# A change to a kernel

A Trainium2 kernel in raw Bass. Each change is traced through the code before it is run; then its result is given, and at the end why.

## The inputs

From the reference program:

~~~python
kernel_name = 'mk_macaron_d1_jaxref_r4_28c420'
~~~

The reference program's inputs, by name, type and shape:

~~~text
L0_attn_x: float32 [1, 4096, 256]
L0_attn_Wk: float32 [256, 256]
L0_attn_Wq: float32 [256, 256]
L0_attn_Wv: float32 [256, 256]
L0_attn_Wo: float32 [256, 256]
L0_attn_bo: float32 [256]
L0_attn_kln_g: float32 [16]
L0_attn_kln_b: float32 [16]
L0_attn_qln_g: float32 [16]
L0_attn_qln_b: float32 [16]
L0_ffn_base_W: float32 [256, 256]
L0_ffn_base_b: float32 [256]
L0_ffn_shared_A: float32 [16, 256]
L0_ffn_shared_B: float32 [256, 16]
L0_ffn_routed_A: float32 [6, 16, 256]
L0_ffn_routed_B: float32 [6, 256, 16]
L0_ffn_router_W: float32 [6, 256]
L0_ffn_router_b: float32 [6]
~~~

## The kernel

This version passes the check below. Parts that the changes do not touch are left out, as marked.

~~~python
import concourse.bass as bass
from concourse import mybir
from contextlib import ExitStack
import math
F32 = mybir.dt.float32
F16 = mybir.dt.float16
BF16 = mybir.dt.bfloat16
I32 = mybir.dt.int32
ALU = mybir.AluOpType
ACTF = mybir.ActivationFunctionType
AX = mybir.AxisListType
T, D = 4096, 256
P = 128
NT = T // P
NH, HS = 16, 16
NE, R = 6, 16
NR = (NE + 1) * R
NA = NR + NE
EPS = 1e-5
CH = 512
NC = T // CH
TC = CH // P
GH = 4
# ... lines 24 to 33 left out
RING = 5
XS = 4
ACC, SIDE = 6, 7
START_BANKS = (7, 5, 4, 3)
NW = 7
# ... lines 39 to 61 left out
UNITS, BATCHES = attention_units()
# ... lines 63 to 83 left out
def prepare(c):
    for k in range(3):
        yield 1.7, "moments1", (c, k)
    for a in range(2):
        yield 0.8, "scale1", (c, a)
# ... lines 89 to 94 stand in the diff
        if n > tiles[0]:
            yield 0.7, "squares", n - 1
        yield 0.3, "square", n
    yield 1.8, "value", (c, 0)
# ... lines 99 to 107 left out
    for stage in ("turnout", "projout"):
# ... lines 109 to 112 left out
def spread(items, first, last):
    items = list(items)
    total = sum(w for w, _, _ in items)
    at, steps = 0.0, {}
    for w, stage, n in items:
        steps.setdefault(first + int(at / total * max(last - first, 1)), []).append((stage, n))
# ... lines 119 to 133 stand in the diff
        for s in steps:
            yield from s.get(k, [])
def schedule():
    yield from startup()
    for stage, n in together(prepare(0), front(0, 0, 1)):
# ... lines 139 to 183 left out
        for stage, n in side[u]:
# ... lines 185 to 195 left out
    for _, stage, n in tail(NC - 1):
        yield stage, n
ORDER = list(schedule())
def general_order(c):
    if c == 0:
        yield from startup()
    else:
        for _, stage, n in front(0, 0, c):
# ... lines 204 to 211 stand in the diff
    if stage == "turnin0":
        return n <= 3
    if stage in ("turn1", "value"):
# ... lines 215 to 219 left out
    def up(self):
        self.n += 1
        return self.sem, 1
    def at(self):
        return self.sem, self.n
class Pass:
    def __init__(self, name, semaphore, order, banks, scalar, x, x_in):
        def s(q):
            return semaphore(f"{name}_{q}")
# ... lines 229 to 235 stand in the diff
        self.sq_ok, self.ss_ok, self.norm_ok, self.high_ok, self.low_ok = (s(q) for q in ("sq_ok", "ss_ok", "norm_ok", "high_ok", "low_ok"))
# ... lines 237 to 250 stand in the diff
def heads(t_):
    return t_.rearrange("p (h c) -> p h c", c=HS)
def build(nc, ap, out, always_general=False):
    ctx = ExitStack()
    with ctx:
        def sb(name, shape, dt=F32):
            return ctx.enter_context(nc.sbuf_tensor(name, shape, dt))
        def semaphore(name):
# ... lines 259 to 264 stand in the diff
        vf = sb("vf", [P, NT, NH, VL])
        ring = sb("ring", [P, RING * 2 * CH])
# ... lines 267 to 273 stand in the diff
        mx = ring[:, GEN0 + 2 * NH:GEN0 + 3 * NH]
        mh = ring[:, GEN0 + 3 * NH:GEN0 + 4 * NH].bitcast(F16)
# ... lines 276 to 285 stand in the diff
        oT = sb("oT", [P, CH])
        att = sb("att", [P, TC, D])
        ones = oT[0:2, 0:CH // 2].bitcast(F16)
        zeros = att[0:2 * NH, :, :].rearrange("p n d -> p (n d)").bitcast(F16)
        ident = sb("ident", [P, P])
        identh = sb("identh", [P, P], F16)
        idents = (ident, identh)
# ... lines 293 to 305 stand in the diff
        gain_rows = sb("gain_rows", [1, 4, HS])
        absg = sb("absg", [P, 4])
        size = sb("size", [P, 2])
        expo = sb("expo", [P, 2], I32)
# ... lines 310 to 316 left out
        lg, ex, fr, fp, rank = ([sb(f"{q}{f}", [P, TC, NE]) for f in range(2)] for q in ("lg", "ex", "fr", "fp", "rank"))
# ... lines 318 to 321 left out
        ss = sb("ss", [P, TC, 2 * NH])
# ... lines 323 to 325 left out
        ps = ctx.enter_context(nc.psum_tensor("ps", [P, 8 * CH], F32))
        def bank(b, n=1):
            return ps[:, b * CH:(b + n) * CH]
# ... lines 329 to 336 stand in the diff
            "gen_in", "gen_mm", "gen_max", "gen_tr", "gen_copy", "gen_out"))
        s_ok, exp_ok, mask_ok, pv, acc_read, bo_ok = (semaphore(q) for q in ("s_ok", "exp_ok", "mask_ok", "pv", "acc_read", "bo_ok"))
        def x_main(c):
            return x_all[:, c % XS, :, :]
        main = Pass("m", semaphore, ORDER, START_BANKS, on_scalar, x_main, lambda c: (x_in[c], 16))
        gen = Pass("g", semaphore, [q for c in range(NC) for q in general_order(c)], (SIDE,), lambda *_: False, lambda c: xg,
# ... lines 343 to 349 stand in the diff
        block = ctx.enter_context(nc.Block())
# ... lines 351 to 357 stand in the diff
            if n >= 1:
                e.wait_ge(K.ss_ok, n)
            if n >= TC and n % TC == 0:
                e.wait_ge(K.high_ok, n)
                e.wait_ge(K.low_ok, n)
            e.wait_ge(*K.done["qk", n])
            e.tensor_tensor(sq[:, :], qn[:, n % TC, :], qn[:, n % TC, :], ALU.mult).then_inc(K.sq_ok, 1)
        def low(e, K, c, b):
            k = TC * c + BLOCKS.index(b)
            e.wait_ge(K.high_ok, k + 1)
            e.tensor_tensor(split[:, 1, b, :], qT[k % 2][:, :], split[:, 0, b, :], ALU.subtract).then_inc(K.low_ok, 1)
        def weight_blocks(k):
# ... lines 370 to 392 stand in the diff
            n0 = c * TC + 2 * a
            return vf[:, n0:n0 + 2, :, 0:HS], bank(b).rearrange("p (n h c) -> p n h c", n=2, c=HS)
        @block.sync
        def _(sp):
            def load_x(c):
                sp.dma_start(x_main(c), x_v[:, c * TC:(c + 1) * TC, :]).then_inc(x_in[c], 16)
            def write_parts(K, c, b):
                k, t = TC * c + BLOCKS.index(b), slice(c * CH, (c + 1) * CH)
                sp.wait_ge(K.low_ok, k + 1)
                sp.dma_start(parts_d[:, b // 2, b % 2 * P:(b % 2 + 1) * P, t].rearrange("s p t -> p s t"), split[:, :, b, :]).then_inc(K.parts_out[b], 16)
                if b >= 2:
                    sp.wait_ge(K.parts_out[b], 16 * (c + 1))
                    rows = parts_d[:, 1, b % 2 * P:(b % 2 + 1) * P, t].rearrange("s (p e d) t -> s e d p t", p=4, e=2)
# ... lines 406 to 408 left out
            def fetch(K, c, g):
# ... lines 410 to 413 left out
                rows = parts_d[:, 0, g * GH * HS:(g + 1) * GH * HS, t].rearrange("s (p e d) t -> s e d p t", p=2, e=2)
                shifts = shift_d[:, g * GH:(g + 1) * GH, t].rearrange("s (p e) t -> e s p t", e=2)
                for e in range(2):
                    for i, s in enumerate(PARTS[0]):
                        sp.dma_start(queries[HR * e + HS * i:HR * e + HS * (i + 1), 2 * g:2 * g + 2, :], rows[s, e]).then_inc(K.q_in[g], 16)
                    sp.dma_start(queries[HR * e + SH:HR * e + SH + 2, 2 * g:2 * g + 2, :], shifts[e]).then_inc(K.q_in[g], 16)
            half = lambda w: w.rearrange("(b p) e -> p b e", p=P)
            load_x(0)
            sp.dma_start(raw_a[0:R, :], ap["shared_A"]).then_inc(W_IN[0], 16)
            sp.dma_start(raw_a[R:NR, :], ap["routed_A"].rearrange("e r d -> (e r) d")).then_inc(W_IN[0], 16)
# ... lines 424 to 436 stand in the diff
                sp.dma_start(keys[HR * e + SH:HR * e + SH + 2, :, :].rearrange("r p (k t) -> r (p k) t", t=CH),
# ... lines 438 to 443 stand in the diff
            value = sp.value_load(flag[0:1, 0:1], min_val=0, max_val=1)
            with sp.If(value == 0):
                sp.wait_ge(shift_in, 32)
                sp.wait_ge(ones_in, 32)
                for c in range(NC):
                    if c >= 1:
                        sp.wait_ge(gen_max, GEN_AT[TC * c])
# ... lines 451 to 480 left out
        def _(pool):
            def select(o, k, pattern, cm, op, fill):
                pool.memset(o, 0.0).then_inc(const, 1)
                pool.wait_ge(const, 2 * k + 1)
                pool.affine_select(out=o, in_=o, compare_op=op, fill=fill, base=0, pattern=pattern,
                                   channel_multiplier=cm).then_inc(const, 1)
            select(ident[:, :], 0, [[-1, P]], 1, ALU.not_equal, 1.0)
            select(identh[:, :], 1, [[-1, P]], 1, ALU.not_equal, 1.0)
# ... lines 489 to 494 stand in the diff
            pool.memset(att[:, :, :], 0.0).then_inc(const, 1)
            pool.memset(vf[:, :, :, HS:HS + 1], 1.0).then_inc(const, 1)
            for stage, n in ORDER:
# ... lines 498 to 509 left out
                elif stage == "mask":
                    tiles = probs[:, n % RING, :].rearrange("p (k t) -> p k t", t=P)
                    pool.wait_ge(exp_ok, n + 1)
                    for part in UNITS[n][3]:
                        m = pool.affine_select(out=tiles[:, part, :], in_=tiles[:, part, :], compare_op=ALU.is_ge, fill=0.0, base=0,
                                               pattern=[[0, len(range(8)[part])], [1, P]], channel_multiplier=-1)
                    m.then_inc(mask_ok, 1)
        @block.scalar
        def _(act):
            half = lambda w: w.rearrange("(b p) r -> p b r", p=P)
            for i, name in enumerate(["qln_g", "qln_b", "kln_g", "kln_b"]):
                act.dma_start(gain_rows[:, i, :], ap[name].rearrange("(a n) -> a n", a=1)).then_inc(rows_in, 16)
# ... lines 522 to 538 stand in the diff
                        act.wait_ge(pv, BATCH_OF[u - RING] + 1)
                    act.wait_ge(s_ok, u + 1)
                    act.activation(probs[:, u % RING, :], bank(2 * (u % SLOTS), 2), ACTF.Exp, bias=0.0, scale=1.0).then_inc(exp_ok, 1)
        @block.vector
        def _(dve):
            def rsqrt_seed(own, y, v, z):
                dve.wait_ge(*own.at())
                dve.tensor_scalar(z.bitcast(I32), v.bitcast(I32), 1, None, ALU.logical_shift_right).then_inc(*own.up())
# ... lines 547 to 576 left out
            def scale(K, ln, c, a):
# ... lines 578 to 582 left out
            def move(K, stage, n):
                dst, src = moved(stage, n, K.bank[stage, n])
                if stage == "value":
# ... lines 586 to 598 stand in the diff
                per_tile = lambda i: r[:, i, :].unsqueeze(2).broadcast_to([P, TC, NE])
                other = e_.unsqueeze(2).broadcast_to([P, TC, NE, NE])
                each = e_.unsqueeze(3).broadcast_to([P, TC, NE, NE])
                coef = [LN2 ** i / math.factorial(i) for i in range(10)]
                dve.wait_ge(*own.at())
                if k == 0:
                    dve.tensor_reduce(r[:, 0, :].unsqueeze(2), l, AX.X, ALU.max).then_inc(*own.up())
                    dve.wait_ge(*own.at())
                    dve.tensor_tensor(l, l, per_tile(0), ALU.subtract).then_inc(*own.up())
# ... lines 608 to 641 left out
                else:
                    dve.tensor_reduce(r[:, 2, :].unsqueeze(2), rank_, AX.X, ALU.add).then_inc(*own.up())
                    dve.wait_ge(*own.at())
                    dve.scalar_tensor_tensor(out=r[:, 3, :], in0=r[:, 1, :], scalar=1e-6, in1=r[:, 2, :], op0=ALU.mult, op1=ALU.add).then_inc(*own.up())
                    dve.wait_ge(*own.at())
                    dve.reciprocal(r[:, 3, :], r[:, 3, :]).then_inc(*own.up())
                    if c >= 1:
                        dve.wait_ge(K.hw_ok[f], 2 * c)
                    dve.wait_ge(*own.at())
                    dve.tensor_tensor(wt[f][:, :, 1:NE + 1], rank_, per_tile(3), ALU.mult).then_inc(K.wt_ok[f], 1)
# ... lines 652 to 670 stand in the diff
            def roots(K, c, k):
# ... lines 672 to 678 stand in the diff
            def norm(K, n):
                q = heads(qn[:, n % TC, :])
                dve.wait_ge(K.sq_ok, n + 1)
                dve.wait_ge(*K.own.at())
                dve.tensor_tensor(q, q, inv[:, n % TC, :].unsqueeze(2).broadcast_to([P, 2 * NH, HS]), ALU.mult).then_inc(K.norm_ok, 1)
            def turn_heads(K, c, b):
# ... lines 685 to 690 left out
                dve.wait_ge(K.ready, K.use["heads", (c, b)])
                g = 2 * (b // 2)
                dve.tensor_scalar(q, bank(K.bank["heads", (c, b)]), scaled[:, g:g + 1], scaled[:, g + 1:g + 2], ALU.mult, ALU.add).then_inc(K.read, 1)
                if c >= 1:
                    dve.wait_ge(K.parts_out[b], 16 * c)
# ... lines 696 to 710 stand in the diff
                    inner(K, int(stage[-1]), n)
                elif stage in ("route0", "route1"):
                    route(K, int(stage[-1]), *n)
                elif stage in ("outer0", "outer1"):
# ... lines 715 to 720 left out
                    norm(K, n)
                elif stage == "heads":
# ... lines 723 to 729 stand in the diff
                                         op0=ALU.mult, op1=ALU.add).then_inc(*own.up())
                dve.wait_ge(*own.at())
                dve.tensor_scalar(size[:, :], size[:, :], 1e-18, 1e18, ALU.max, ALU.min).then_inc(*own.up())
                dve.wait_ge(*own.at())
                dve.tensor_scalar(expo[:, :], size[:, :].bitcast(I32), 23, None, ALU.logical_shift_right).then_inc(*own.up())
# ... lines 735 to 737 left out
                dve.tensor_tensor(size[:, 0:1], size[:, 1:2], size[:, 0:1], ALU.subtract).then_inc(*own.up())
                dve.wait_ge(*own.at())
                dve.tensor_scalar(expo[:, 0:1], size[:, 0:1], 0.5, 127.0, ALU.mult, ALU.add).then_inc(*own.up())
                dve.wait_ge(*own.at())
                dve.tensor_scalar(expo[:, 1:2], expo[:, 0:1], -1.0, 254.0, ALU.mult, ALU.add).then_inc(*own.up())
                dve.wait_ge(*own.at())
                dve.tensor_scalar(size[:, :].bitcast(I32), expo[:, :], 23, None, ALU.logical_shift_left).then_inc(*own.up())
                dve.wait_ge(*own.at())
                for i in range(4):
                    dve.scalar_tensor_tensor(out=scaled[:, i:i + 1], in0=gains[:, i:i + 1], scalar=SCALE, in1=size[:, i // 2:i // 2 + 1],
# ... lines 748 to 753 stand in the diff
            dve.tensor_tensor(gain_rows[:, :, :], gain_rows[:, :, :], gain_rows[:, :, :], ALU.mult).then_inc(*own.up())
            dve.wait_ge(*own.at())
            dve.tensor_reduce(bound[:, 4:8].unsqueeze(2), gain_rows[:, :, :], AX.X, ALU.add).then_inc(*own.up())
            bv = bound[:, :].rearrange("p (k b c) -> p k b c", k=4, c=2)
            dve.wait_ge(bnd_root, 1)
            dve.scalar_tensor_tensor(out=bound[:, 12:14], in0=bv[:, 0, :, 0], scalar=float(HS) ** 0.5, in1=bv[:, 2, :, 1],
                                     op0=ALU.mult, op1=ALU.add).then_inc(*own.up())
            dve.wait_ge(*own.at())
            dve.tensor_tensor(bound[:, 14:15], bound[:, 12:13], bound[:, 13:14], ALU.mult).then_inc(*own.up())
            dve.wait_ge(*own.at())
            dve.tensor_scalar(bound[:, 15:16], bound[:, 14:15], SCALE * SCALE, -1.0 if always_general else SAFE, ALU.mult, ALU.is_le).then_inc(*own.up())
            dve.wait_ge(*own.at())
            dve.tensor_copy(flag[:, :], bound[:, 15:16]).then_inc(*own.up())
            dve.memset(bank(ACC), 0.0).then_inc(zeroed, 1)
            dve.wait_ge(*own.at())
            value = dve.value_load(flag[0:1, 0:1], min_val=0, max_val=1)
            with dve.If(value == 0):
# ... lines 771 to 779 stand in the diff
                        if stage == "weigh0":
                            weigh(dve, gen, 0, n)
                        elif stage == "heads":
                            low(dve, gen, *n)
                    for n in range(TC * c, TC * (c + 1)):
                        dve.wait_ge(*gen.own.at())
                        for i, (h, k, j0) in enumerate(GEN[n]):
                            dve.wait_ge(gen_mm, GEN_AT[n] + i + 1)
                            dve.tensor_reduce(mx2[:, h, k:k + 1], bank(0, 4)[:, 0:min(4 * CH, (n + 1) * P - j0)], AX.X, ALU.max).then_inc(gen_max, 1)
# ... lines 789 to 809 left out
            for stage, n in ORDER:
# ... lines 811 to 817 left out
                elif stage == "divide":
                    g = n % NG
                    tiles = bank(main.bank["divide", n]).rearrange("p (n q c) -> p n q c", n=TC, q=GH)
                    dve.wait_ge(main.ready, main.use["divide", n])
                    dve.reciprocal(den[:, :, :], tiles[:, :, :, HS]).then_inc(*main.own.up())
                    dve.wait_ge(*main.own.at())
                    dve.tensor_tensor(att[:, :, g * GH * HS:(g + 1) * GH * HS].rearrange("p n (q c) -> p n q c", q=GH), tiles[:, :, :, 0:HS],
                                      den[:, :, :].unsqueeze(3).broadcast_to([P, TC, GH, HS]), ALU.mult).then_inc(main.read, 1)
                elif stage == "projout":
                    c, a = n
# ... lines 828 to 834 stand in the diff
                return pe.matmul(o, lhsT, rhs, start=start, stop=stop, skip_group_check=True)
            def side_bank(K, key):
# ... lines 837 to 849 stand in the diff
                b = side_bank(K, key)
                pe.wait_ge(const, NCONST)
# ... lines 852 to 855 left out
                m.then_inc(K.ready, 1)
            def inner(K, f, c):
                key = (f"inner{f}", c)
                b = side_bank(K, key)
                pe.wait_ge(K.w_ok, 1)
                for a in range(2):
# ... lines 862 to 868 stand in the diff
                b = side_bank(K, key)
                pe.wait_ge(K.hw_ok[f], 2 * (c + 1))
                for i in range(TC):
                    m = pe.transpose(b[0:NR + 1, i * P:(i + 1) * P], h4[f][:, i, :], ident[:, :])
                m.then_inc(K.ready, 1)
            def outer(K, f, c, a):
# ... lines 875 to 897 stand in the diff
                pe.wait_ge(K.w_ok, 6)
                for i in range(2):
# ... lines 900 to 906 stand in the diff
                pe.wait_ge(K.norm_ok, TC * (c + 1))
                for i in range(TC):
                    m = pe.transpose(o[:, i * P:(i + 1) * P], qn[:, i, b * P:(b + 1) * P], ident[:, :])
                m.then_inc(K.ready, 1)
# ... lines 911 to 916 stand in the diff
                    turn(K, 1, *n)
                elif stage == "inner0":
# ... lines 919 to 961 left out
            def scores(u):
                c, g, blocks, _ = UNITS[u]
# ... lines 964 to 979 left out
            def values(b):
                c, g, units, masked, first, last = BATCHES[b]
# ... lines 982 to 992 left out
                blocks = sorted([(q0, h % GH, h, j, w, u, bk, col) for u in units for h, j, q0, w, bk, col in UNITS[u][2]])
# ... lines 994 to 998 left out
            for stage, n in ORDER:
# ... lines 1000 to 1010 left out
                elif stage == "turnout":
                    c, a = n
                    b = side_bank(main, (stage, n))
                    pe.wait_ge(*main.done["divide", NG * c + NG - 1])
# ... lines 1015 to 1017 left out
                    m.then_inc(main.ready, 1)
                elif stage == "projout":
                    c, a = n
                    b = side_bank(main, (stage, n))
# ... lines 1022 to 1029 stand in the diff
                elif stage == "inner1":
                    inner(main, 1, n)
                elif stage == "turnin1":
# ... lines 1033 to 1056 left out
~~~

## The check

Each version is built for the chip and then run in the instruction-level simulator with its race detector on. The run must end, and the outputs must be finite and agree with the reference within bounds. A version can fail by a data race, a semaphore race, a deadlock, NaN or inf, wrong values, a read of memory that it has not written, or a refusal by the build. The simulator fills memory that was never written with NaN and refuses most reads of bytes that still belong to an earlier tile.

## Change 1, to the kernel above

~~~diff
--- before.py
+++ after.py
@@ -89,6 +89,8 @@
     for a in range(2):
         yield 1.5, "turn1", (c, a)
     yield 0, "addbo", c
+    if c == 0:
+        yield 0, "balance", 0
     tiles = range(TC * c, TC * (c + 1))
     for n in tiles:
         yield 1.8, "qk", n
@@ -119,15 +121,11 @@
         at += w
     return steps
 def startup():
-    yield "weight", 0
-    yield "balance", 0
-    after = {("turn0", (0, 0)): [1, 2], ("inner0", 0): [3, 4], ("route0", (0, 2)): [5, 6]}
+    after = {("scale0", (0, 1)): [("sizes", 0)], ("turn0", (0, 1)): [("weight", 0)], ("route0", (0, 5)): [("weight", 1), ("weight", 2)],
+             ("turnin0", 0): [("sizes", 1)], ("outer0", (0, 1)): [("weight", 3), ("weight", 4), ("weight", 5), ("weight", 6)]}
     for _, stage, n in front(0, 0, 0):
         yield stage, n
-        for k in after.get((stage, n), []):
-            yield "weight", k
-        if (stage, n) == ("turnin0", 0):
-            yield "centre", 0
+        yield from after.get((stage, n), [])
 def together(*lists):
     steps = [spread(items, 0, 400) for items in lists]
     for k in range(401):
@@ -204,8 +202,9 @@
             yield stage, n
     for _, stage, n in prepare(c):
         yield stage, n
-BANK_STAGES = ("turn0", "turn1", "turn2", "inner0", "inner1", "turnin0", "turnin1", "outer0", "outer1", "qk", "value", "heads",
+BANK_STAGES = ("sizes", "turn0", "turn1", "turn2", "inner0", "inner1", "turnin0", "turnin1", "outer0", "outer1", "qk", "value", "heads",
                "divide", "turnout", "projout")
+SPLIT_STAGES = ("turn0", "turn1", "turn2", "turnin0", "turnin1", "turnout")
 def on_scalar(stage, n):
     if stage == "turn0":
         return n[0] <= 3
@@ -229,7 +228,8 @@
         self.x, self.x_in = x, x_in
         self.ready, self.read, self.read_act = s("ready"), s("read"), s("read_act")
         self.own = Step(s("own"))
-        self.w_turned, self.w_ok, self.centred = s("w_turned"), s("w_ok"), s("centred")
+        self.w_turned, self.w_high, self.w_ok, self.sid_ok = s("w_turned"), s("w_high"), s("w_ok"), s("sid_ok")
+        self.high_act = s("high_act")
         self.xn_ok = [s(f"xn_ok{i}") for i in range(3)]
         self.wt_ok = [s(f"wt_ok{i}") for i in range(2)]
         self.hw_ok = [s(f"hw_ok{i}") for i in range(2)]
@@ -237,14 +237,17 @@
         self.parts_out = [s(f"parts_out{b}") for b in range(4)]
         self.k_in = [[s(f"k_in{c}_{i}") for i in range(2)] for c in range(NC)]
         self.q_in = [s(f"q_in{g}") for g in range(NG)]
-        self.use, self.bank, self.done, self.last, self.scalar = {}, {}, {}, {}, scalar
+        self.use, self.bank, self.done, self.last, self.scalar, self.high = {}, {}, {}, {}, scalar, {}
         held, count, rotate = {}, {self.read: 0, self.read_act: 0}, True
         for stage, n in order:
             rotate = rotate and stage != "scores"
             if stage in BANK_STAGES:
                 i = len(self.use)
                 b = banks[i % len(banks)] if rotate else SIDE
-                reader = self.read_act if scalar(stage, n) else self.read
+                parts = stage in SPLIT_STAGES
+                if parts and scalar(stage, n):
+                    self.high[stage, n] = (self.high_act, len(self.high) + 1)
+                reader = self.read_act if scalar(stage, n) and not parts else self.read
                 count[reader] += 1
                 self.use[stage, n], self.bank[stage, n], self.last[stage, n] = i + 1, b, held.get(b)
                 self.done[stage, n] = held[b] = (reader, count[reader])
@@ -259,6 +262,7 @@
             return ctx.enter_context(nc.semaphore(name))
         parts_d = nc.dram_tensor("parts_d", [2, 2, NH * HS, T], F16, kind="Internal").ap()
         shift_d = nc.dram_tensor("shift_d", [2, NH, T], F16, kind="Internal").ap()
+        gains_d = nc.dram_tensor("gains_d", [4, P], F32, kind="Internal").ap()
         x_all = sb("x", [P, XS, TC, D])
         keys = sb("keys", [P, NH // 2, T], F16)
         queries = sb("queries", [P, NH // 2, CH], F16)
@@ -267,7 +271,7 @@
         probs = ring[:, :].rearrange("p (s c) -> p s c", s=RING)
         wraw = ring[:, 0:NW * 2 * D].rearrange("p (s a d) -> p s a d", s=NW, a=2)
         raw_a = wraw[:, 0, 0, :]
-        raw_b = wraw[:, 2, :, 0:NR]
+        raw_b = wraw[:, 2, :, 0:NR + 1]
         xg = ring[:, NW * 2 * D:(NW + 2) * 2 * D].rearrange("p (n d) -> p n d", n=TC)
         GEN0 = (NW + 2) * 2 * D
         mx2 = ring[:, GEN0:GEN0 + 2 * NH].rearrange("p (h k) -> p h k", h=NH)
@@ -276,10 +280,13 @@
         mT = ring[0:2 * NH, GEN0 + 4 * NH:GEN0 + 4 * NH + P // 2].bitcast(F16)
         area = [sb("area0", [P, 2 * CH]), sb("area1", [P, 4 * CH]), sb("area2", [P, 2 * CH])]
         xn = [q[:, 0:TC * D].rearrange("p (n d) -> p n d", n=TC) for q in area]
-        hT = [area[q][0:NR + 1, 0:CH] for q in (0, 2)]
+        hT = [area[q][0:NR + 1, 0:CH].bitcast(F16).rearrange("p (s t) -> p s t", s=2) for q in (0, 2)]
         h4 = [area[q][:, CH:CH + TC * (NR + 1)].rearrange("p (n c) -> p n c", n=TC) for q in (0, 2)]
         qn = area[1][:, :].rearrange("p (n c) -> p n c", n=TC)
-        xnT = [sb(f"xnT{i}", [P, 2, CH]) for i in range(3)]
+        xnT = [sb(f"xnT{i}", [P, 2, 2, CH], F16) for i in range(3)]
+        turners = xnT[2][:, :, :, :].rearrange("p s a t -> p (s a t)").bitcast(F32).rearrange("p (k c) -> p k c", c=P)
+        ones_sq = turners[:, NW, :]
+        centring = area[2][:, 0:P]
         sq = sb("sq", [P, CH])
         qT = (sq, sb("qT", [P, CH]))
         split = sb("split", [P, 2, 4, CH], F16)
@@ -293,13 +300,19 @@
         identb = sb("identb", [P, P], BF16)
         maskN = sb("maskN", [P, P], BF16)
         tri = sb("tri", [P, NE, NE], BF16)
-        baseT = sb("baseT", [P, 2, D])
-        aT = sb("aT", [P, 2, NA])
-        bT = sb("bT", [NR + 1, D])
-        qkT = sb("qkT", [P, 2, 2 * D])
-        vT = sb("vT", [P, 2, D])
-        woT = sb("woT", [P, 2, D])
-        wmean = sb("wmean", [P, 2, 2 * NH])
+        baseT = sb("baseT", [P, 2, 2, D], F16)
+        aT = sb("aT", [P, 2, 2, NA], F16)
+        bT = sb("bT", [NR + 1, 2, D], F16)
+        qkT = sb("qkT", [P, 2, 2, 2 * D], F16)
+        vT = sb("vT", [P, 2, 2, D], F16)
+        woT = sb("woT", [P, 2, 2, D], F16)
+        sums = sb("sums", [P, 8])
+        wf = sb("wf", [P, 4])
+        wi = sb("wi", [P, 4], I32)
+        wx = sb("wx", [P, 8])
+        wxi = sb("wxi", [P, 8], I32)
+        power = [sb(f"power{i}", [P, 8]) for i in range(2)]
+        epsq = sb("epsq", [P, 2])
         rb = sb("rb", [P, NE])
         bo = sb("bo", [P, D])
         gains = sb("gains", [P, 4])
@@ -329,8 +342,9 @@
         x_in = [semaphore(f"x_in{c}") for c in range(NC)]
         out_done = [semaphore(f"out_done{c}") for c in range(NC)]
         W_IN = [semaphore(f"w_in{k}") for k in range(NW)]
-        W_NEED = [48, 16, 16 * (NE + 1), 16, 16, 16, 16]
-        gains_in, rows_in, vec_in, bias_in = (semaphore(q) for q in ("gains_in", "rows_in", "vec_in", "bias_in"))
+        W_NEED = [48, 16, 16 * (NE + 3), 16, 16, 16, 16]
+        gains_in, rows_in, vec_in, gains_out = (semaphore(q) for q in ("gains_in", "rows_in", "vec_in", "gains_out"))
+        sums_zero, sums_ok = semaphore("sums_zero"), semaphore("sums_ok")
         ones_in, shift_in = semaphore("ones_in"), semaphore("shift_in")
         const, zeroed, bnd, bnd_root = (semaphore(q) for q in ("const", "zeroed", "bnd", "bnd_root"))
         gen_in, gen_mm, gen_max, gen_tr, gen_copy, gen_out = (semaphore(q) for q in (
@@ -343,7 +357,7 @@
                    lambda c: (gen_in, 16 * (c + 1)))
         out_v = out[0].rearrange("(n p) d -> p n d", p=P)
         x_v = ap["x"][0].rearrange("(n p) d -> p n d", p=P)
-        NCONST = 15
+        NCONST = 23
         gen_parts = {}
         GEN = {n: [(h, k, j0) for h in range(NH) for k, j0 in enumerate(range(0, (n + 1) * P, 4 * CH))] for n in range(NT)}
         GEN_AT = [sum(len(GEN[m]) for m in range(n)) for n in range(NT + 1)]
@@ -351,7 +365,7 @@
         def weigh(e, K, f, c):
             e.wait_ge(K.wt_ok[f], c + 1)
             e.wait_ge(*K.done[f"inner{f}", c])
-            e.memset(h4[f][:, :, NR:NR + 1], 1.0).then_inc(K.hw_ok[f], 1)
+            e.tensor_copy(h4[f][:, :, NR:NR + 1], power[0][:, 6:7].unsqueeze(1).broadcast_to([P, TC, 1])).then_inc(K.hw_ok[f], 1)
             e.tensor_tensor(h4[f][:, :, 0:NR].rearrange("p n (e r) -> p n e r", r=R), h4[f][:, :, 0:NR].rearrange("p n (e r) -> p n e r", r=R),
                             wt[f][:, :, :].unsqueeze(3).broadcast_to([P, TC, NE + 1, R]), ALU.mult).then_inc(K.hw_ok[f], 1)
         def square(e, K, n):
@@ -370,23 +384,23 @@
             if k == 0:
                 return [(raw_a[0:NA, ib * P:(ib + 1) * P], NA, P, ib * NA) for ib in range(2)]
             if k == 2:
-                return [(raw_b[:, ob, :], P, NR, ob * P) for ob in range(2)]
+                return [(raw_b[:, ob, :], P, NR + 1, ob * P) for ob in range(2)]
             return [(wraw[:, k, ob, ib * P:(ib + 1) * P], P, P, ib * D + ob * P) for ib in range(2) for ob in range(2)]
-        def weight_target(k):
+        def weight_target(k, part):
             b = bank(k % 3)
             if k == 0:
-                return aT[:, :, :], b[:, 0:2 * NA].rearrange("p (a c) -> p a c", a=2)
+                return aT[:, part, :, :], b[:, 0:2 * NA].rearrange("p (a c) -> p a c", a=2)
             if k == 2:
-                return bT[0:NR, :], b[0:NR, 0:D]
-            dst = {1: baseT[:, :, :], 3: qkT[:, :, 0:D], 4: qkT[:, :, D:2 * D], 5: vT[:, :, :], 6: woT[:, :, :]}[k]
+                return bT[0:NR + 1, part, :], b[0:NR + 1, 0:D]
+            dst = {1: baseT[:, part, :, :], 3: qkT[:, part, :, 0:D], 4: qkT[:, part, :, D:2 * D], 5: vT[:, part, :, :], 6: woT[:, part, :, :]}[k]
             return dst, b.rearrange("p (a c) -> p a c", a=2)
-        def moved(stage, n, b):
+        def moved(stage, n, b, part=0):
             if stage in ("turn0", "turn1", "turn2", "turnout"):
                 c, a = n
                 i = {"turn0": 0, "turn1": 1, "turn2": 2, "turnout": 2}[stage]
-                return xnT[i][:, :, a * D:(a + 1) * D], bank(b).rearrange("p (b t) -> p b t", b=2)
+                return xnT[i][:, part, :, a * D:(a + 1) * D], bank(b).rearrange("p (b t) -> p b t", b=2)
             if stage in ("turnin0", "turnin1"):
-                return hT[int(stage[-1])], bank(b)[0:NR + 1, :]
+                return hT[int(stage[-1])][:, part, :], bank(b)[0:NR + 1, :]
             if stage == "qk":
                 return qn[:, n % TC, :], bank(b)
             c, a = n
@@ -424,13 +438,11 @@
             sp.dma_start(raw_a[NR:NA, :], ap["router_W"]).then_inc(W_IN[0], 16)
             sp.dma_start(wraw[:, 1, :, :], half(ap["base_W"])).then_inc(W_IN[1], 16)
             sp.dma_start(rb[:, :], ap["router_b"].partition_broadcast(P)).then_inc(vec_in, 16)
-            sp.dma_start(bT[NR:NR + 1, :], ap["base_b"].rearrange("(a n) -> a n", a=1)).then_inc(bias_in, 16)
             for k, name in ((3, "Wq"), (4, "Wk"), (5, "Wv"), (6, "Wo")):
                 sp.dma_start(wraw[:, k, :, :], half(ap[name])).then_inc(W_IN[k], 16)
             load_x(1)
             for i, name in enumerate(["qln_g", "qln_b", "kln_g", "kln_b"]):
-                for h in range(P // HS):
-                    sp.dma_start(gains[h * HS:(h + 1) * HS, i:i + 1], ap[name].rearrange("(a n) -> a n", n=1)).then_inc(gains_in, 16)
+                sp.dma_start(gains_d[i].rearrange("(h n) -> h n", n=HS), ap[name].partition_broadcast(P // HS)).then_inc(gains_out, 16)
             sp.dma_start(bo[:, :], ap["bo"].partition_broadcast(P)).then_inc(vec_in, 16)
             sp.wait_ge(const, NCONST)
             for e in range(2):
@@ -438,6 +450,9 @@
                              ones.unsqueeze(1).broadcast_to([2, NH // 2 * NC, CH])).then_inc(ones_in, 16)
             for i in range(2):
                 sp.dma_start(shift_d.rearrange("r h t -> (r h) t")[:, i * T // 2:(i + 1) * T // 2], zeros).then_inc(shift_in, 16)
+            sp.wait_ge(gains_out, 64)
+            for i in range(4):
+                sp.dma_start(gains[:, i:i + 1], gains_d[i].rearrange("(a n) -> a n", n=1)).then_inc(gains_in, 16)
             load_x(2)
             load_x(3)
             sp.wait_ge(bnd, FLAG_STEPS)
@@ -489,6 +504,18 @@
             select(identb[:, :], 2, [[-1, P]], 1, ALU.not_equal, 1.0)
             select(maskN[:, :], 3, [[-1, P]], 1, ALU.is_ge, NEG)
             select(tri[:, :, :], 4, [[-1, NE], [1, NE]], 0, ALU.is_ge, 1.0)
+            pool.memset(ones_sq, 1.0).then_inc(const, 1)
+            pool.memset(centring, -1.0 / HS).then_inc(const, 1)
+            per_head = centring.rearrange("p (h c) -> p h c", c=HS)
+            pool.wait_ge(const, 12)
+            pool.affine_select(out=per_head, in_=per_head, compare_op=ALU.is_ge, fill=0.0, base=0, pattern=[[-HS, P // HS], [0, HS]],
+                               channel_multiplier=1).then_inc(const, 1)
+            pool.wait_ge(const, 13)
+            pool.affine_select(out=per_head, in_=per_head, compare_op=ALU.is_ge, fill=0.0, base=HS - 1, pattern=[[HS, P // HS], [0, HS]],
+                               channel_multiplier=-1).then_inc(const, 1)
+            pool.wait_ge(const, 14)
+            pool.affine_select(out=centring, in_=centring, compare_op=ALU.not_equal, fill=1.0 - 1.0 / HS, base=0, pattern=[[-1, P]],
+                               channel_multiplier=1).then_inc(const, 1)
             for f in range(2):
                 pool.memset(wt[f][:, :, 0:1], 1.0).then_inc(const, 1)
             pool.memset(oT[0:2, 0:CH // 2].bitcast(F16), SHIFT).then_inc(const, 1)
@@ -522,17 +549,30 @@
             act.dma_start(raw_b[:, :, 0:R], half(ap["shared_B"])).then_inc(W_IN[2], 16)
             for e_ in range(NE):
                 act.dma_start(raw_b[:, :, R + e_ * R:R + (e_ + 1) * R], half(ap["routed_B"][e_])).then_inc(W_IN[2], 16)
+            for b in range(2):
+                act.dma_start(raw_b[:, b, NR:NR + 1], ap["base_b"][b * P:(b + 1) * P].rearrange("(a n) -> a n", n=1)).then_inc(W_IN[2], 16)
             act.wait_ge(bnd, 3)
             act.activation(bound[:, 8:12], bound[:, 4:8], ACTF.Sqrt, bias=0.0, scale=1.0).then_inc(bnd_root, 1)
+            act.wait_ge(sums_zero, 1)
+            for k in range(NW):
+                raw = raw_a[0:NA, :] if k == 0 else raw_b if k == 2 else wraw[:, k, :, :]
+                rows = NA if k == 0 else P
+                col = k if k < 3 else k + 1
+                scrap = sq[0:rows, 0:D] if k == 0 else sq[:, 0:2 * (NR + 1)].rearrange("p (a c) -> p a c", a=2) if k == 2 else sq[:, :].rearrange("p (a c) -> p a c", a=2)
+                if k >= 1:
+                    act.wait_ge(sums_ok, k)
+                act.wait_ge(W_IN[k], W_NEED[k])
+                act.activation(scrap, raw, ACTF.Square, bias=0.0, scale=1.0, accum_out=sums[0:rows, col:col + 1]).then_inc(sums_ok, 1)
             for stage, n in ORDER:
                 if stage == "weight":
-                    dst, src = weight_target(n)
+                    dst, src = weight_target(n, 0)
                     act.wait_ge(main.w_turned, n + 1)
-                    act.activation(dst, src, ACTF.Copy).then_inc(main.w_ok, 1)
+                    act.activation(dst, src, ACTF.Copy).then_inc(main.w_high, 1)
                 elif stage in BANK_STAGES and on_scalar(stage, n):
                     act.wait_ge(main.ready, main.use[stage, n])
                     dst, src = moved(stage, n, main.bank[stage, n])
-                    act.activation(dst, src, ACTF.Copy).then_inc(main.read_act, 1)
+                    m = act.activation(dst, src, ACTF.Copy)
+                    m.then_inc(main.high_act if stage in SPLIT_STAGES else main.read_act, 1)
                 elif stage == "exp":
                     u = n
                     if u >= RING:
@@ -586,13 +626,72 @@
                     dve.wait_ge(const, NCONST)
                 dve.wait_ge(K.ready, K.use[stage, n])
                 dve.tensor_copy(dst, src).then_inc(K.read, 1)
+            def move_parts(K, stage, n):
+                high, src = moved(stage, n, K.bank[stage, n])
+                low = moved(stage, n, K.bank[stage, n], 1)[0]
+                if K.scalar(stage, n):
+                    dve.wait_ge(*K.high[stage, n])
+                else:
+                    dve.wait_ge(K.ready, K.use[stage, n])
+                    dve.tensor_copy(high, src).then_inc(*K.own.up())
+                    dve.wait_ge(*K.own.at())
+                dve.tensor_tensor(low, src, high, ALU.subtract).then_inc(K.read, 1)
+            def sizes(K, s):
+                own, key = K.own, ("sizes", s)
+                dve.wait_ge(K.ready, K.use[key])
+                dve.tensor_scalar(wf[:, :], bank(K.bank[key])[:, 0:4], 1e-30, 1e30, ALU.max, ALU.min).then_inc(K.read, 1)
+                dve.wait_ge(*K.done[key])
+                dve.tensor_scalar(wi[:, :], wf[:, :].bitcast(I32), 23, None, ALU.logical_shift_right).then_inc(*own.up())
+                dve.wait_ge(*own.at())
+                dve.tensor_copy(wf[:, :], wi[:, :]).then_inc(*own.up())
+                dve.wait_ge(*own.at())
+                dve.tensor_scalar(wi[:, :], wf[:, :], -0.5, 71.5, ALU.mult, ALU.add).then_inc(*own.up())
+                dve.wait_ge(*own.at())
+                dve.tensor_copy(wf[:, :], wi[:, :]).then_inc(*own.up())
+                dve.wait_ge(*own.at())
+                col = lambda t_, i: t_[:, i:i + 1]
+                if s == 0:
+                    dve.tensor_tensor(col(wx, 7), col(wf, 1), col(wf, 2), ALU.subtract).then_inc(*own.up())
+                    dve.tensor_copy(wx[:, 0:3:2], wf[:, 0:3:2]).then_inc(*own.up())
+                    dve.tensor_scalar(col(wx, 4), col(wf, 0), -1.0, None, ALU.mult).then_inc(*own.up())
+                    dve.wait_ge(*own.at())
+                    dve.tensor_scalar(col(wx, 7), col(wx, 7), 6.0, 12.0, ALU.add, ALU.min).then_inc(*own.up())
+                    dve.wait_ge(*own.at())
+                    dve.scalar_tensor_tensor(out=col(wx, 6), in0=col(wf, 0), scalar=2.0, in1=col(wx, 7), op0=ALU.add, op1=ALU.min).then_inc(*own.up())
+                    dve.wait_ge(*own.at())
+                    dve.tensor_tensor(col(wx, 1), col(wx, 6), col(wf, 2), ALU.add).then_inc(*own.up())
+                    dve.tensor_tensor(col(wx, 3), col(wx, 6), col(wf, 0), ALU.subtract).then_inc(*own.up())
+                    dve.wait_ge(*own.at())
+                    dve.tensor_scalar(col(wx, 5), col(wx, 1), -1.0, -1.0, ALU.mult, ALU.add).then_inc(*own.up())
+                else:
+                    dve.tensor_copy(wx[:, 0:4], wf[:, :]).then_inc(*own.up())
+                    dve.tensor_scalar(wx[:, 4:6], wf[:, 0:2], 2.0, None, ALU.mult).then_inc(*own.up())
+                    dve.scalar_tensor_tensor(out=col(wx, 6), in0=col(wf, 2), scalar=-1.0, in1=col(wf, 3), op0=ALU.mult, op1=ALU.subtract).then_inc(*own.up())
+                dve.wait_ge(*own.at())
+                dve.tensor_scalar(wx[:, :], wx[:, :], -126.0, 126.0, ALU.max, ALU.min).then_inc(*own.up())
+                dve.wait_ge(*own.at())
+                dve.tensor_scalar(wxi[:, :], wx[:, :], 127.0, None, ALU.add).then_inc(*own.up())
+                dve.wait_ge(*own.at())
+                dve.tensor_scalar(power[s][:, :].bitcast(I32), wxi[:, :], 23, None, ALU.logical_shift_left).then_inc(*own.up())
+                dve.wait_ge(const, NCONST)
+                dve.wait_ge(*own.at())
+                for i in range(3 if s == 0 else 4):
+                    square_ = centring if s == 1 and i < 2 else ident[:, :]
+                    dve.tensor_scalar(turners[:, 3 * s + i, :], square_, col(power[s], i), None, ALU.mult).then_inc(K.sid_ok, 1)
+                if s == 1:
+                    dve.tensor_scalar(epsq[:, :], power[1][:, 4:6], EPS, None, ALU.mult).then_inc(*own.up())
+            def weight_low(K, k):
+                high, src = weight_target(k, 0)
+                dve.wait_ge(K.w_high, k + 1)
+                dve.tensor_tensor(weight_target(k, 1)[0], src, high, ALU.subtract).then_inc(K.w_ok, 1)
             def inner(K, f, c):
                 key = (f"inner{f}", c)
                 tiles = bank(K.bank[key])[:, 0:TC * NA].rearrange("p (n c) -> p n c", n=TC)
                 dve.wait_ge(vec_in, 32)
                 dve.wait_ge(K.ready, K.use[key])
-                dve.tensor_tensor(lg[f][:, :, :], tiles[:, :, NR:NA], rb[:, :].unsqueeze(1).broadcast_to([P, TC, NE]), ALU.add).then_inc(*K.own.up())
-                dve.tensor_copy(h4[f][:, :, 0:NR], tiles[:, :, 0:NR]).then_inc(K.read, 1)
+                dve.scalar_tensor_tensor(out=lg[f][:, :, :], in0=tiles[:, :, NR:NA], scalar=power[0][:, 4:5],
+                                         in1=rb[:, :].unsqueeze(1).broadcast_to([P, TC, NE]), op0=ALU.mult, op1=ALU.add).then_inc(*K.own.up())
+                dve.tensor_scalar(h4[f][:, :, 0:NR], tiles[:, :, 0:NR], power[0][:, 3:4], None, ALU.mult).then_inc(K.read, 1)
             def route(K, f, c, k):
                 own, l, e_, ip_, fp_, fr_ = K.own, lg[f][:, :, :], ex[f][:, :, :], ip[f][:, :, :], fp[f][:, :, :], fr[f][:, :, :]
                 gt_, eq_, rank_, r = gt[f][:, :, :, :], eq[f][:, :, :, :], rank[f][:, :, :], r3[f]
@@ -652,19 +751,8 @@
             def outer(K, f, c, a):
                 key, x = (f"outer{f}", (c, a)), K.x(c)[:, 2 * a:2 * a + 2, :]
                 dve.wait_ge(K.ready, K.use[key])
-                dve.scalar_tensor_tensor(out=x, in0=bank(K.bank[key]).rearrange("p (n d) -> p n d", n=2), scalar=0.5, in1=x,
+                dve.scalar_tensor_tensor(out=x, in0=bank(K.bank[key]).rearrange("p (n d) -> p n d", n=2), scalar=power[0][:, 5:6], in1=x,
                                          op0=ALU.mult, op1=ALU.add).then_inc(K.read, 1)
-            def centre(K):
-                def per_head(w):
-                    return w.rearrange("p a (h c) -> p a h c", c=HS)
-                dve.wait_ge(K.w_ok, 5)
-                dve.tensor_reduce(wmean[:, :, :].unsqueeze(3), per_head(qkT[:, :, :]), AX.X, ALU.add).then_inc(*K.own.up())
-                dve.wait_ge(*K.own.at())
-                dve.tensor_scalar(wmean[:, :, :], wmean[:, :, :], 1.0 / HS, None, ALU.mult).then_inc(*K.own.up())
-                dve.wait_ge(*K.own.at())
-                for ib in range(2):
-                    dve.tensor_tensor(heads(qkT[:, ib, :]), heads(qkT[:, ib, :]),
-                                      wmean[:, ib, :].unsqueeze(2).broadcast_to([P, 2 * NH, HS]), ALU.subtract).then_inc(K.centred, 1)
             def sum_squares(K, n):
                 dve.wait_ge(K.sq_ok, n + 1)
                 dve.tensor_reduce(ss[:, n % TC, :].unsqueeze(2), heads(sq[:, :]), AX.X, ALU.add).then_inc(K.ss_ok, 1)
@@ -672,7 +760,9 @@
                 v, y, z = (t_[:, :, :].rearrange("p n h -> p (n h)") for t_ in (ss, inv, tmp))
                 if k == 0:
                     dve.wait_ge(K.ss_ok, TC * (c + 1))
-                    dve.tensor_scalar(v, v, 1.0 / HS, EPS, ALU.mult, ALU.add).then_inc(*K.own.up())
+                    for i in range(2):
+                        part = ss[:, :, i * NH:(i + 1) * NH]
+                        dve.tensor_scalar(part, part, 1.0 / HS, epsq[:, i:i + 1], ALU.mult, ALU.add).then_inc(*K.own.up())
                     rsqrt_seed(K.own, y, v, z)
                 else:
                     rsqrt_steps(K.own, y, v, z, k)
@@ -696,15 +786,19 @@
                 dve.wait_ge(*K.done["heads", (c, b)])
                 dve.tensor_copy(split[:, 0, b, :], q).then_inc(K.high_ok, 1)
             def front_and_heads(K, stage, n):
-                if stage == "centre":
-                    centre(K)
-                elif stage == "balance":
+                if stage == "balance":
                     balance(K)
+                elif stage == "sizes":
+                    sizes(K, n)
+                elif stage == "weight":
+                    weight_low(K, n)
                 elif stage in ("moments0", "moments1", "moments2"):
                     moments(K, int(stage[-1]), *n)
                 elif stage in ("scale0", "scale1", "scale2"):
                     scale(K, int(stage[-1]), *n)
-                elif stage in ("turn0", "turn1", "turn2", "turnin0", "turnin1", "turnout", "qk", "value"):
+                elif stage in SPLIT_STAGES:
+                    move_parts(K, stage, n)
+                elif stage in ("qk", "value"):
                     if not K.scalar(stage, n):
                         move(K, stage, n)
                 elif stage in ("inner0", "inner1"):
@@ -723,7 +817,7 @@
                     turn_heads(K, *n)
             def balance(K):
                 own = K.own
-                dve.wait_ge(gains_in, 16 * 4 * P // HS)
+                dve.wait_ge(gains_in, 64)
                 dve.scalar_tensor_tensor(out=absg[:, :], in0=gains[:, :], scalar=-1.0, in1=gains[:, :], op0=ALU.mult, op1=ALU.max).then_inc(*own.up())
                 dve.wait_ge(*own.at())
                 dve.scalar_tensor_tensor(out=size[:, :], in0=absg[:, 0::2], scalar=float(HS) ** 0.5, in1=absg[:, 1::2],
@@ -748,6 +842,7 @@
                                              op0=ALU.mult, op1=ALU.mult).then_inc(*own.up())
                 K.balanced = own.at()
             own = Step(bnd)
+            dve.memset(sums[:, :], 0.0).then_inc(sums_zero, 1)
             dve.wait_ge(rows_in, 64)
             dve.tensor_reduce(bound[:, 0:4].unsqueeze(2), gain_rows[:, :, :], AX.X, ALU.max, apply_absolute_value=True).then_inc(*own.up())
             dve.wait_ge(*own.at())
@@ -771,9 +866,9 @@
                 for c in range(NC):
                     for stage, n in general_order(c):
                         if stage == "weight":
-                            dst, src = weight_target(n)
+                            dst, src = weight_target(n, 0)
                             dve.wait_ge(gen.w_turned, n + 1)
-                            dve.tensor_copy(dst, src).then_inc(gen.w_ok, 1)
+                            dve.tensor_copy(dst, src).then_inc(gen.w_high, 1)
                         elif stage == "square":
                             square(dve, gen, n)
                         front_and_heads(gen, stage, n)
@@ -828,7 +923,8 @@
                     x = x_main(c)[:, 2 * a:2 * a + 2, :]
                     dve.wait_ge(bo_ok, c + 1)
                     dve.wait_ge(main.ready, main.use[stage, n])
-                    dve.tensor_tensor(x, bank(main.bank[stage, n]).rearrange("p (n d) -> p n d", n=2), x, ALU.add).then_inc(main.read, 1)
+                    dve.scalar_tensor_tensor(out=x, in0=bank(main.bank[stage, n]).rearrange("p (n d) -> p n d", n=2), scalar=power[1][:, 6:7], in1=x,
+                                             op0=ALU.mult, op1=ALU.add).then_inc(main.read, 1)
         @block.tensor
         def _(pe):
             def mm(o, lhsT, rhs, start, stop):
@@ -837,13 +933,24 @@
                 if K.last[key]:
                     pe.wait_ge(*K.last[key])
                 return bank(K.bank[key])
+            def mm_parts(o, lhsT, rhs, start, stop):
+                mm(o, lhsT(0), rhs(0), start, False)
+                mm(o, lhsT(0), rhs(1), False, False)
+                return mm(o, lhsT(1), rhs(0), False, stop)
+            def sizes(K, s):
+                key = ("sizes", s)
+                b = side_bank(K, key)
+                pe.wait_ge(const, NCONST)
+                pe.wait_ge(sums_ok, 3 if s == 0 else NW)
+                mm(b[:, 0:4], ones_sq, sums[:, 4 * s:4 * s + 4], True, True).then_inc(K.ready, 1)
             def weight(K, k):
                 if k >= 3:
                     pe.wait_ge(K.w_ok, k - 2)
-                pe.wait_ge(const, NCONST)
+                pe.wait_ge(K.sid_ok, k + 1)
                 pe.wait_ge(W_IN[k], W_NEED[k])
-                for src, rows, cols, at in weight_blocks(k):
-                    m = pe.transpose(bank(k % 3)[0:cols, at:at + rows], src, ident[0:rows, 0:rows])
+                blocks = weight_blocks(k)
+                for i, (src, rows, cols, at) in enumerate(blocks):
+                    m = mm(bank(k % 3)[0:cols, at:at + rows], src, turners[0:rows, k, 0:rows], i == 0, i == len(blocks) - 1)
                 m.then_inc(K.w_turned, 1)
             def turn(K, ln, c, a):
                 key = (f"turn{ln}", (c, a))
@@ -862,7 +969,8 @@
                     pe.wait_ge(*K.done[f"turn{2 * f}", (c, a)])
                 for i in range(TC):
                     for ib in range(2):
-                        m = mm(b[:, i * NA:(i + 1) * NA], xnT[2 * f][:, ib, i * P:(i + 1) * P], aT[:, ib, :], i == 0 and ib == 0, i == TC - 1 and ib == 1)
+                        m = mm_parts(b[:, i * NA:(i + 1) * NA], lambda s: xnT[2 * f][:, s, ib, i * P:(i + 1) * P], lambda s: aT[:, s, ib, :],
+                                     i == 0 and ib == 0, i == TC - 1 and ib == 1)
                 m.then_inc(K.ready, 1)
             def turn_inner(K, f, c):
                 key = (f"turnin{f}", c)
@@ -875,23 +983,22 @@
                 key = (f"outer{f}", (c, a))
                 b = side_bank(K, key)
                 pe.wait_ge(K.w_ok, 3)
-                pe.wait_ge(bias_in, 16)
                 pe.wait_ge(*K.done[f"turnin{f}", c])
                 for i in range(2):
                     t = slice((2 * a + i) * P, (2 * a + i + 1) * P)
                     o = b[:, i * D:(i + 1) * D]
-                    mm(o, xnT[2 * f][:, 0, t], baseT[:, 0, :], i == 0, False)
-                    mm(o, xnT[2 * f][:, 1, t], baseT[:, 1, :], False, False)
-                    m = mm(o, hT[f][:, t], bT[:, :], False, i == 1)
+                    for ib in range(2):
+                        mm_parts(o, lambda s: xnT[2 * f][:, s, ib, t], lambda s: baseT[:, s, ib, :], i == 0 and ib == 0, False)
+                    m = mm_parts(o, lambda s: hT[f][:, s, t], lambda s: bT[:, s, :], False, i == 1)
                 m.then_inc(K.ready, 1)
             def project(K, n):
                 c, t = n // TC, slice(n % TC * P, (n % TC + 1) * P)
                 b = side_bank(K, ("qk", n))
-                pe.wait_ge(K.centred, 2)
+                pe.wait_ge(K.w_ok, 5)
                 for i in range(2):
                     pe.wait_ge(*K.done["turn1", (c, i)])
                 for ib in range(2):
-                    m = mm(b, xnT[1][:, ib, t], qkT[:, ib, :], ib == 0, ib == 1)
+                    m = mm_parts(b, lambda s: xnT[1][:, s, ib, t], lambda s: qkT[:, s, ib, :], ib == 0, ib == 1)
                 m.then_inc(K.ready, 1)
             def value(K, c, a):
                 b = side_bank(K, ("value", (c, a)))
@@ -900,7 +1007,8 @@
                     pe.wait_ge(*K.done["turn1", (c, i)])
                 for i in range(2):
                     for ib in range(2):
-                        m = mm(b[:, i * D:(i + 1) * D], xnT[1][:, ib, (2 * a + i) * P:(2 * a + i + 1) * P], vT[:, ib, :], i == 0 and ib == 0, i == 1 and ib == 1)
+                        m = mm_parts(b[:, i * D:(i + 1) * D], lambda s: xnT[1][:, s, ib, (2 * a + i) * P:(2 * a + i + 1) * P],
+                                     lambda s: vT[:, s, ib, :], i == 0 and ib == 0, i == 1 and ib == 1)
                 m.then_inc(K.ready, 1)
             def turn_heads(K, c, b):
                 o = side_bank(K, ("heads", (c, b)))
@@ -911,6 +1019,8 @@
             def front_and_heads(K, stage, n):
                 if stage == "weight":
                     weight(K, n)
+                elif stage == "sizes":
+                    sizes(K, n)
                 elif stage == "turn0":
                     turn(K, 0, *n)
                 elif stage == "turn1":
@@ -1022,8 +1132,8 @@
                     pe.wait_ge(*main.done["turnout", n])
                     for i in range(2):
                         for ib in range(2):
-                            m = mm(b[:, i * D:(i + 1) * D], xnT[2][:, ib, (2 * a + i) * P:(2 * a + i + 1) * P], woT[:, ib, :],
-                                   i == 0 and ib == 0, i == 1 and ib == 1)
+                            m = mm_parts(b[:, i * D:(i + 1) * D], lambda s: xnT[2][:, s, ib, (2 * a + i) * P:(2 * a + i + 1) * P],
+                                         lambda s: woT[:, s, ib, :], i == 0 and ib == 0, i == 1 and ib == 1)
                     m.then_inc(main.ready, 1)
                 elif stage == "turn2":
                     turn(main, 2, *n)
~~~

### Trace

1. The diff in order.
   - `prepare` yields `balance` for chunk 0 after `addbo`. `startup` drops `weight 0`, `balance` and `centre`, and spreads `sizes` 0 and 1 and weights 0 to 6.
   - `BANK_STAGES` gains `sizes`; `SPLIT_STAGES` is new.
   - `Pass` gains `w_high`, `sid_ok`, `high_act` and `self.high`, and loses `centred`. Split stages always count on `read`.
   - `gains_d` is a new DRAM tensor. `raw_b` grows to NR+1 columns. `hT`, `xnT` and the weight tiles become F16 with a parts dimension.
   - `turners` and `ones_sq` alias `xnT[2]`; `centring` aliases `area[2]`. `sums`, `wf`, `wi`, `wx`, `wxi`, `power` and `epsq` are new.
   - `W_NEED[2]` changes, `gains_out`, `sums_zero` and `sums_ok` are added, and `NCONST` goes from 15 to 23.
   - `weight_blocks`, `weight_target` and `moved` take the new layout; `weigh` copies its last column from `power[0]`.
   - Sync: the base_b load is removed and gains go through DRAM.
   - Pool: two memsets and three selects are added on `const`.
   - Scalar: base_b columns, seven Square passes and high parts are added.
   - Vector: `move_parts`, `sizes`, `weight_low` and scaled evacuations are added, and `centre` is removed.
   - Tensor: `mm_parts` and `sizes` are added; weights become matmuls by `turners`.

2. `NCONST` is a hand count, so the increments of `const` are counted. Before the change, each `select` gives two: `pool.memset(o, 0.0).then_inc(const, 1)` and the affine_select's `.then_inc(const, 1)`. Indices k=0..4 (ident, identh, identb, maskN, tri) bring it to 10. Inside them `pool.wait_ge(const, 2 * k + 1)` asks 1, 3, 5, 7, 9, which fits exactly. Then the `wt` memsets give 12, the `oT` memset 13, `att` 14 and the `vf` ones column 15. This equals the old `NCONST = 15`.

3. The same count after the change: tri ends at 10. `pool.memset(ones_sq, 1.0)` gives 11 and `pool.memset(centring, -1.0 / HS)` gives 12. `pool.wait_ge(const, 12)` is met. The first select on `per_head` gives 13 and `wait_ge(const, 13)` is met. The second gives 14 and `wait_ge(const, 14)` is met. The `not_equal` select gives 15. Then wt f=0 gives 16, wt f=1 gives 17, oT 18, att 19, vf 20. The final value is 20, while `NCONST = 23` is three higher.

4. Could three further increments exist? The hunk's header adds 12 lines, and the 12 lines shown are two memsets, the `per_head` line, three waits and three two-line selects. The hunk starts at 489 → 504, an offset of 15, and the following Scalar hunk starts at 522 → 549, an offset of 27, so no added line is missing between them. Lines 498 to 509 of Pool's stage loop are left out but unchanged. The old constant 15 was completed by the five selects and five memsets alone, and the added waits 12, 13, 14 agree with a semaphore that only these instructions step. The printed Vector, Tensor and Sync lines only wait on `const`, and the Scalar lines do not use it. The printed total stays at 20.

5. Who waits for 23? Sync: after `bo`, `sp.wait_ge(const, NCONST)` precedes the `ones_in` and `shift_in` DMAs, the `gains_out` wait, load_x(2), load_x(3) and the flag read. Tensor: `sizes` has `pe.wait_ge(const, NCONST)` before `sums_ok`. Vector: `sizes` has `dve.wait_ge(const, NCONST)` before the `turners` writes. A wait of 23 against a final 20 never passes.

6. How far do the other engines get? Vector's prologue zeroes `sums`, forms `bound` and `flag`, and reaches ORDER, since it waits for `rows_in` and `bnd_root`, neither of which needs `const`. Scalar runs `Square` seven times with `sums_ok` going 1..7; the `W_IN` loads sit before Sync's stalled wait or, for `W_IN[2]`, in Scalar's own stream before the `Square` passes, so they land. `startup` yields `("sizes", 0)` after `("scale0", (0, 1))`. Tensor there holds at `const >= 23`, so `main.ready` is never raised, and Vector holds at `dve.wait_ge(K.ready, K.use[key])`. Output is never produced. The general branch is no way round, since Tensor's `sizes` has the same wait there.

7. Could the build refuse first? `xnT` is 2·2·512·2 = 4096 bytes per partition, as 2·512·4 was. `baseT` is 2048 bytes both times, and `aT`, `bT`, `qkT`, `vT` and `woT` likewise keep their size. The small new tiles hold 200 bytes and the removed `wmean` held 256. `turners` is 4096/4 = 1024 floats = 8·128, so `turners[:, NW, :]` with NW=7 is the last block. `hT` is 512 floats = 1024 halves = 2·512. The seen shapes fit.

8. Operand legality: `ones_sq` and `sums` are both F32 in the size matmul, weights and turners are both F32, and all split matmuls are F16 with F16. `dve.tensor_tensor(low, src, high, ...)` has one PSUM input and one SBUF input, within the Trainium skill's PSUM rule of at most one PSUM tensor input for VectorE. Pool touches only SBUF, which the same rule requires.

9. Is there an earlier race? `scrap` is `sq`, written by Scalar in sequence with `sums_ok` waits between passes. Its next user `square` stands in a later stage that needs projected values, which need `w_ok`. `sums` is zeroed before `sums_zero`, and Tensor reads it behind `sums_ok`. `centring` occupies `area[2]` columns 0 to 127, and its Pool writes are chained by waits 12, 13, 14. The first three passes use `W_NEED` 48, 16 and 144; the last is 1 shared + 6 routed + 2 base_b DMAs = 9·16. Nothing fails before the stall.

10. `gains_out`: four DMAs give 64 and the wait asks 64; they are issued before the stall. `gains_in` is never raised because Sync stops first. `balance` would wait on it, yet Vector has already stopped at `sizes`.

11. Weighing: the stall at `const >= 23` with a maximum of 20 holds on every schedule and comes before any output is written. Nothing seen in the build or in the early instructions precedes it. The forecast is a hang, with Sync and Tensor waiting on `const` and Vector and Scalar stuck behind Tensor.

Verdict before the run: it deadlocks (chance of passing: 3 in 100).

### Result

The version deadlocked.

~~~text
DeadlockException: Deadlock detected!
simulate(): machine quiescent with 29 timeline(s) still parked — deadlock:
  core 0 I-1263: parked on SemWait { wait: SyncWait { sync_type: semaphore, id: 159, ant_name: Some("m_wt_ok0"), wait_mode: sem_ge_imm, wait_value: Some(1), wait_reg: None }, receive_overhead_ns: 8 }
  core 0 I-18410: parked on SemWait { wait: SyncWait { sync_type: semaphore, id: 131, ant_name: Some("const"), wait_mode: sem_ge_imm, wait_value: Some(23), wait_reg: None }, receive_overhead_ns: 12 }
  core 0 I-1946: parked on SemWait { wait: SyncWait { sync_type: semaphore, id: 147, ant_name: Some("m_ready"), wait_mode: sem_ge_imm, wait_value: Some(2), wait_reg: None }, receive_overhead_ns: 8 }
[cut]
~~~

## Trying a fix

Steps 3 and 5 found this fault: the message parks I-18410 on `const` at 23, while Pool's printed increments end at 20. `NCONST = 23` must become 20. The parked `m_ready` and `m_wt_ok0` waits follow downstream; the message is cut. One constant repairs every waiter.

~~~diff
--- before.py
+++ after.py
@@ -358,5 +358,5 @@
         out_v = out[0].rearrange("(n p) d -> p n d", p=P)
         x_v = ap["x"][0].rearrange("(n p) d -> p n d", p=P)
-        NCONST = 23
+        NCONST = 20
         gen_parts = {}
         GEN = {n: [(h, k, j0) for h in range(NH) for k, j0 in enumerate(range(0, (n + 1) * P, 4 * CH))] for n in range(NT)}
~~~

Pool reaches 20 only after the vf ones column, so a wait for 20 passes and still covers every constant: `ones_sq`, the three selects on `centring`, and the later memsets. The remaining risk is a second fault beyond the stall, in the exponents of `sizes`, the aliases in `xnT[2]`, or the split products. The printed counts of `sid_ok`, `w_ok` and `gains_in` agree, so a pass is likely. Chance of passing: 88 in 100.

The patched version passed the check.

The run confirms that 20 is reached and suffices for the build and the simulator's check; the patched version was not run on a chip. The patch cures the fault: the waits now ask for the true total, so they still follow the last constant's write. It gives up no overlap and no part of the change, and no other printed count needs mending.

## Why change 1 failed

The deciding rule comes from the code: a `wait_ge` above the sum of all increments is never met. Before the change the hand-written constant equalled the sum exactly, and that equality protected these lines. With the true sum restored, each wait for `NCONST` passes only after every constant is written.

A chip would hang as well, since the unsatisfiable wait is in the program; the Trainium skill's page on debugging hangs lists unsatisfiable semaphore waits as a usual cause.

The trace in hindsight. Steps 3 to 5 decided it, and they hold.

One side remark is false. Step 8 says of Pool and PSUM "which the same rule requires". The bar on GpSimd touching PSUM is a separate rule from VectorE's limit of one PSUM tensor input.

Step 4 met the left-out Pool lines 498 to 509 and rested on the old total of 15. The patched version's pass at 20 shows that at least 20 increments arrive and that waiting for 20 is enough. It also shows that the build, shape and race checks of steps 7 to 9 missed no fault that the check catches.

To carry over. When a change adds setup instructions that increment a semaphore whose total is a hand-written constant, recount every increment, loops and helper calls included, and compare the sum with the constant that all consumers wait for.
